# A change to a kernel

A Trainium2 kernel in Tile. Each change is traced through the code before it is run; then its result is given, and at the end why.

## The inputs

From the reference program:

~~~python
kernel_name = 'mk_sandwich_d1_jaxref_r4_72d827'
_drawn_inputs = setup_inputs
def setup_inputs(seed: int=0):
    np.random.seed(seed)
    _w = jnp.asarray
    def _L0_attn_setup():
        import jax, jax.numpy as jnp
        import numpy as np
        D_MODEL = 256
        NUM_HEADS = 16
        D_H = D_MODEL // NUM_HEADS
        BATCH, SEQ = (4, 512)
        key = jax.random.key(seed)
        kx, kq, kk, kv, ko = jax.random.split(key, 5)
        sigma = (2.0 / (D_MODEL + D_MODEL)) ** 0.5
        def trunc(k):
            return jax.random.truncated_normal(k, -3.0, 3.0, (D_MODEL, D_MODEL), dtype=jnp.float32) * sigma
        return {'x': jax.random.normal(kx, (BATCH, SEQ, D_MODEL), dtype=jnp.float32), 'Wq': trunc(kq), 'Wk': trunc(kk), 'Wv': trunc(kv), 'Wo': trunc(ko)}
    _L0_attn_in = _L0_attn_setup()
    def _L0_ffn_setup():
        import jax, jax.numpy as jnp
        import numpy as np
        ALPHA = 1.702
        LIMIT = 7.0
        TOP_K = 2
        key = jax.random.key(seed)
        ks = jax.random.split(key, 4)
        B, S, H, E, I = (2, 256, 256, 8, 512)
        return {'hidden_states': jax.random.normal(ks[0], (B, S, H), jnp.float32), 'router_weight': jax.random.normal(ks[1], (E, H), jnp.float32), 'router_bias': jnp.zeros((E,), jnp.float32), 'gate_up_proj': jax.random.normal(ks[2], (E, H, 2 * I), jnp.float32) * 0.02, 'gate_up_bias': jnp.zeros((E, 2 * I), jnp.float32), 'down_proj': jax.random.normal(ks[3], (E, I, H), jnp.float32) * 0.02, 'down_bias': jnp.zeros((E, H), jnp.float32)}
    _L0_ffn_in = _L0_ffn_setup()
    _d = {'L0_attn_x': _L0_attn_in['x'], 'L0_attn_Wq': _L0_attn_in['Wq'], 'L0_attn_Wk': _L0_attn_in['Wk'], 'L0_attn_Wv': _L0_attn_in['Wv'], 'L0_attn_Wo': _L0_attn_in['Wo'], 'L0_ffn_router_weight': _L0_ffn_in['router_weight'], 'L0_ffn_router_bias': _L0_ffn_in['router_bias'], 'L0_ffn_gate_up_proj': _L0_ffn_in['gate_up_proj'], 'L0_ffn_gate_up_bias': _L0_ffn_in['gate_up_bias'], 'L0_ffn_down_proj': _L0_ffn_in['down_proj'], 'L0_ffn_down_bias': _L0_ffn_in['down_bias']}
    _x0 = _d['L0_attn_x']
    _d['L0_attn_x'] = jax.random.normal(jax.random.fold_in(jax.random.key(seed), 1), (8, 1024, 256), dtype=_x0.dtype)
    del _x0
    return _d
def setup_inputs(seed=0):
    import zlib
    import numpy as np
    out = dict(_drawn_inputs(seed))
    spreads = {'L0_ffn_router_bias': (0.0, 0.486),
     'L0_ffn_gate_up_bias': (0.0, 0.1),
     'L0_ffn_down_bias': (0.0, 0.1)}
    factors = {}
    for name, (base, spread) in spreads.items():
        noise = np.random.default_rng([zlib.crc32(name.encode()), seed]).standard_normal(out[name].shape)
        drawn = base * np.exp(spread * noise) if base else spread * noise
        out[name] = jnp.asarray(drawn.astype(out[name].dtype))
    for name, factor in factors.items():
        out[name] = (out[name] * factor).astype(out[name].dtype)
    return out
~~~

## The kernel

This version passes the check below. Parts that the changes do not touch are left out, as marked.

~~~python
import itertools
from collections import deque
from contextlib import ExitStack
import concourse.bass as bass
import concourse.tile as tile
from concourse import mybir
from concourse.bass import ds, ts
from concourse.masks import make_identity
from concourse._compat import with_exitstack
F32 = mybir.dt.float32
AF = mybir.ActivationFunctionType
ALU = mybir.AluOpType
AX = mybir.AxisListType
PSUM = bass.MemoryType.PSUM
P = 128
# ... lines 16 to 19 left out
def piece(pe=0.0, dve=0.0, act=0.0, pool=0.0, after=0):
    return (pe, dve, act, pool), after
class Job:
    def __init__(self, gen, now):
        self.gen = gen
        self._next(now)
    def _next(self, now):
        got = next(self.gen, None)
        self.done = got is None
# ... lines 29 to 55 left out
):
    nc = tc.nc
    B, S, D = x.shape
    H = 16
    DH = D // H
    HS = 32
    HG = P // HS
    NG = H // HG
    VS = DH + 1
    KT = D // P
    NB = S // P
    QC = 512
    NC = S // QC
# ... lines 69 to 71 left out
    TB = 512
    NT = B * S // TB
    NTB = TB // P
    I32 = mybir.dt.int32
    TOPK = 2
    TS = 256
    TN = TS // P
    R = B * S + TS
# ... lines 80 to 82 left out
    NTILES = FULL + HALVES
# ... lines 84 to 91 left out
    small = ctx.enter_context(tc.tile_pool(name="small", bufs=4))
# ... lines 93 to 120 left out
    before = const.tile([P, P], F32, name="before")
# ... lines 122 to 144 left out
    wT = {
# ... lines 146 to 154 left out
    routed = []
# ... lines 156 to 177 left out
    def load_x(b):
        xt = x_buffer(f"x_{b}")[:, : NB * D].rearrange("p (n d) -> p n d", n=NB)
        for t in range(NB // NTB):
            nc.sync.dma_start(out=xt[:, ts(t, NTB), :], in_=x_t[b * (NB // NTB) + t])
        return xt
    xs = {0: load_x(0)}
# ... lines 184 to 203 left out
    def loaded(ap, most, engine=mybir.EngineType.SP):
# ... lines 205 to 208 left out
    def slot_rows(at, n=TN):
        return xs_dram[ds(at, n * P), :].rearrange("(n p) d -> p n d", p=P)
    def blocks(i):
        return TN if i < FULL else 1
    def fill_tails():
# ... lines 214 to 217 left out
        for e in range(E):
            at = loaded(itail[0:1, e : e + 1], E * R)
            apart(nc.sync.dma_start(out=slot_rows(at), in_=zeros), "xs")
    LATE = 4
# ... lines 222 to 231 left out
    def table(nr):
        yield piece(dve=0.8)
# ... lines 234 to 237 left out
        most = taken
# ... lines 239 to 242 left out
        else:
            spare = tp.tile([P, KT, QC], F32, tag="aT0", name=f"spare_{nr}")
            most = spare[:, 1, 5 * NTILES - E : 5 * NTILES]
# ... lines 246 to 259 left out
        yield piece(dve=0.6)
        nf = tp.tile([P, NT + 1, E], F32, tag="nf", name=f"nf_{nr}")
        nc.vector.tensor_copy(nf, ni)
        yield piece(dve=0.7)
        if not first_ones:
            over = spare[:, 0, : NT * E].rearrange("p (r e) -> p r e", e=E)
# ... lines 266 to 284 left out
        yield piece(pe=0.6, dve=0.2, after=3 if first_ones else 5)
        ps = bank([P, 3], F32, name=f"segps_{nr}")
# ... lines 287 to 295 left out
        yield piece(pe=0.3, dve=0.9, after=2)
        ps = bank([P, 3], F32, name=f"firstps_{nr}")
# ... lines 298 to 314 left out
        at = tp.tile([P, 1], F32, tag="at", name=f"at_{nr}")
# ... lines 316 to 320 left out
        yield piece(dve=1.0)
# ... lines 322 to 328 left out
        if not first_ones:
            yield piece(dve=0.9)
            nc.vector.tensor_tensor(alone[:, 1:2], at, ends[:, 1:2], ALU.add)
            left = spare[:, 1, :NTILES]
# ... lines 333 to 340 left out
        yield piece(pe=0.5, dve=0.6, after=2 if first_ones else 5)
        ps = bank([P, 2, NTILES], F32, name=f"tabps_{nr}")
# ... lines 343 to 431 left out
        yield piece(dve=0.2)
# ... lines 433 to 436 left out
        yield piece(pool=1.1, after=1)
# ... lines 438 to 453 left out
    tp = ctx.enter_context(tc.tile_pool(name="tables", bufs=1))
# ... lines 455 to 461 left out
    with ExitStack() as attn:
        ap0 = attn.enter_context(tc.tile_pool(name="attn0", bufs=1))
        ap1 = attn.enter_context(tc.tile_pool(name="attn1", bufs=1))
# ... lines 465 to 467 left out
        fourth.append(attn.enter_context(tc.tile_pool(name="ps_c", bufs=1, space=PSUM)))
        NU = 3
        vps, qPs, kPs = [], [], []
        uns, xnTs = {}, {}
        for i in range(2):
            vps.append(ap1.tile([P, NB, H * VS + HS - VS], F32, name=f"vpad{i}"))
        for i in range(NU):
            qPs.append(ap1.tile([P, S], F32, name=f"qP{i}"))
            kPs.append(ap1.tile([P, S], F32, name=f"kP{i}"))
        mxs = [ap1.tile([P, HG, NB, 3], F32, name=f"mx{i}") for i in range(2)]
        nm = ap1.tile([P, HS], F32, name="nm")
        def fill(i):
            in_order(nc.gpsimd.memset(qPs[i], 0.0))
            in_order(nc.gpsimd.memset(kPs[i], 1.0))
# ... lines 482 to 494 left out
        def begin():
# ... lines 496 to 513 left out
            xnTs[0] = ap0.tile([P, KT, S], F32, tag="xnT", name="xnT_0")
# ... lines 515 to 521 left out
            def apply(t, mv, rstd):
# ... lines 523 to 531 left out
                for n in range(NTB):
                    of = xt[:, t * NTB + n, :]
                    if n % 2 and t == 0:
                        ln_apply(xn[:, n, :], of, mv, rstd, n)
                    else:
                        nc.scalar.activation(
                            xn[:, n, :], of, AF.Identity,
# ... lines 539 to 541 left out
            for name in ("q", "k"):
                uns[0, 0, name] = ap0.tile(
                    [P, S], F32, tag=f"un{name}", name=f"un{name}_0_0"
                )
            fill(0)
            got = all_of(steps[0])
            for kt in range(KT):
# ... lines 549 to 551 left out
            xn = apply(0, *got)
            got = all_of(steps[1])
            for kt in range(KT):
                weights("k", wr["k"], kt)
            for kt in range(KT):
                turn_x(0, 0, xn, kt)
            xn = apply(1, *got)
            for t in range(NC):
                if t:
                    for kt in range(KT):
# ... lines 562 to 564 left out
                spread(0, ts(t, QC))
            for mx in mxs:
                in_order(nc.gpsimd.memset(mx, NEG))
# ... lines 568 to 570 left out
            for i in range(1, NU):
                fill(i)
            return wr
        def others(wr):
# ... lines 575 to 582 left out
            for name in ("v", "o"):
                for kt in range(KT):
# ... lines 585 to 587 left out
            ps = bank([P, KT, E], F32, name="rps")
            for kt in range(KT):
                nc.tensor.transpose(ps[:, kt, :], rwr[:, ts(kt, P)], ident[:E, :E])
# ... lines 591 to 596 left out
            nc.vector.tensor_scalar(bias[:, :, FT:], bias[:, :, FT:], 1.0, None, ALU.add)
            nc.sync.dma_start(
                out=bias_dram[:, :, : 2 * FT].rearrange("e p c -> p e c"), in_=bias
            )
            for e in range(E):
# ... lines 602 to 629 stand in the diff
                    vps[b % 2][:, ts(n2, 2), : H * VS].rearrange(
                        "p n (h c) -> p n h c", c=VS
                    )[:, :, :, :DH],
                    ps.rearrange("p n (h d) -> p n h d", d=DH),
                )
        def project_chunk(b, g2, name, c):
            ps = bank([P, QC], F32, name=f"pj{name}_{b}_{g2}_{c}")
            for kt in range(KT):
                nc.tensor.matmul(
                    ps, lhsT=wT[name][:, kt, ts(g2, P)], rhs=xnTs[b][:, kt, ts(c, QC)],
                    start=(kt == 0), stop=(kt == KT - 1),
                )
            nc.scalar.copy(uns[b, g2, name][:, ts(c, QC)], ps)
        def project(b, g2):
            for name in ("q", "k"):
                uns[b, g2, name] = ap0.tile(
# ... lines 646 to 652 stand in the diff
            row = qPs[u % NU].rearrange("(h r) (a n s) -> h r a n s", r=HS, n=TN, s=D)
            for a in range(S // (TN * D) if u >= NU else 0):
                nc.sync.dma_start(out=row[:, DH, a], in_=zeros[:HG, :, :D])
            for name, dsts in (("q", qPs), ("k", kPs)):
                for hh in range(HG):
                    nc.sync.dma_start(
                        out=dsts[u % NU][ds(hh * HS, DH), cols],
                        in_=uns[b, g // 2, name][ds((g % 2 * HG + hh) * DH, DH), cols],
                    )
        n = QC // P
# ... lines 663 to 688 stand in the diff
            mx = mxs[u % 2]
            edges = {}
            def rows():
                yield piece(dve=0.3)
                nc.vector.tensor_reduce(
                    nm.rearrange("p (h i) -> p h i", i=NB), mx, AX.X, ALU.max, negate=True,
# ... lines 695 to 697 left out
                for s in range(P // HS):
                    nc.vector.transpose(nmT[:, ts(s, HS)], nm[ts(s, HS), :])
                yield piece()
                for hh in range(HG):
                    nc.sync.dma_start(
                        out=qP[hh * HS + DH : hh * HS + DH + 1, :].rearrange(
                            "o (i q) -> o i q", q=P
                        ),
                        in_=nmT[ts(hh, NB), :],
                    )
            left = [K + NB // 2]
            def counted_off():
                left[0] -= 1
                if not left[0]:
                    rows_of[u] = start(urgent, rows())
            def pair_of_heads(k, pair):
                kind, tiles = MAXIMA[k]
                ps = ps_a.tile([P, 2, QC], F32, tag="a", name=f"sa_{u}_{k}_{pair}")
                blocks = ps.rearrange("p h (b k) -> p h b k", k=P)
                heads = ts(pair, 2)
                def score(hh, part):
                    i, c, w = tiles[part]
                    at = sum(t[2] for t in tiles[:part])
                    r = ds((2 * pair + hh) * HS, HS)
                    nc.tensor.matmul(
                        ps[:, hh, ds(at, w)], lhsT=qP[r, ts(i, P)], rhs=kP[r, ds(c * QC, w)],
# ... lines 724 to 730 stand in the diff
                    i, c, w = tiles[0]
                    if kind == EDGE:
                        nc.vector.tensor_reduce(
                            mx[:, heads, i, 0:1], ps[:, :, : 3 * P], AX.X, ALU.max
                        )
                    elif kind == WHOLE:
                        nc.vector.tensor_reduce(mx[:, heads, i, 2:3], ps, AX.X, ALU.max)
                    elif w == P:
                        nc.vector.tensor_reduce(
                            mx[:, heads, tiles[1][0], 0:1], ps[:, :, P : 3 * P], AX.X, ALU.max
                        )
                    else:
                        nc.vector.tensor_reduce(
                            mx[:, heads, i : tiles[1][0] + 1 : n, 0], blocks[:, :, 0:4:2, :],
                            AX.X, ALU.max,
                        )
# ... lines 747 to 758 stand in the diff
                    edges[i] = ap2.tile([P, HG, 2, P], F32, tag="edge", name=f"edge_{u}_{i}")
                return edges[i]
            def masked_edges(i):
                d = edges.pop(i)
                yield piece(pool=1.25)
                in_order(nc.gpsimd.affine_select(
                    out=d, in_=d, compare_op=ALU.is_ge, fill=NEG,
# ... lines 766 to 776 stand in the diff
        def values_tiles(u):
            b, g = divmod(u, NG)
            qP, kP, vp = qPs[u % NU], kPs[u % NU], vps[b % 2]
            state = {}
            def pair_of_heads(k, pair, own):
                if k not in state:
                    state[k] = ptp.tile([P, HG, QC], F32, tag="pT", name=f"pT_{u}_{k}")
                pT = state[k]
                if own:
                    both = ps_a.tile([P, 2, QC], F32, tag="a", name=f"sb_{u}_{k}_{pair}")
                    banks = [both[:, hh, :] for hh in range(2)]
                else:
                    banks = [
                        bank([P, QC], F32, name=f"sb_{u}_{k}_{2 * pair + hh}") for hh in range(2)
                    ]
                def score(hh, at, j, q0, w):
                    r = ds((2 * pair + hh) * HS, HS)
                    nc.tensor.matmul(
                        banks[hh][:, ds(at, w)], lhsT=kP[r, ts(j, P)], rhs=qP[r, ds(q0, w)],
                        start=True, stop=True,
# ... lines 797 to 805 stand in the diff
                        nc.scalar.activation(pT[:, ts(pair, 2), :], both, AF.Exp)
                        return
                    for hh in range(2):
                        nc.scalar.activation(pT[:, 2 * pair + hh, :], banks[hh], AF.Exp)
                return scores, exps
            def masked(k):
                at = 0
                for _, j, q0, w in CELLS[k]:
                    if q0 == j * P:
                        d = state[k][:, :, ds(at, P)]
                        in_order(nc.gpsimd.affine_select(
                            out=d, in_=d, compare_op=ALU.is_ge, fill=0.0,
                            base=0, pattern=[[0, HG], [1, P]], channel_multiplier=-1,
                        ))
                    at += w
            def weighted(part):
                base, width = PARTS[part]
                cells = []
                for k in range(K):
                    at = 0
                    for of, j, q0, w in CELLS[k]:
                        if of == part:
                            cells.append((k, at, j, q0 - base, w))
                        at += w
                cells.sort(key=lambda cell: cell[2:])
                av = bank([P, width], F32, name=f"av_{u}_{part}")
                for nth, (k, at, j, q0, w) in enumerate(cells):
                    for hh in range(HG):
                        nc.tensor.matmul(
                            av[ds(hh * HS, HS), ds(q0, w)],
                            lhsT=vp[:, j, ds((g * HG + hh) * VS, HS)],
                            rhs=state[k][:, hh, ds(at, w)],
# ... lines 838 to 840 left out
                for k in list(state):
                    if k < last or last == K - 1:
                        del state[k]
                def turned():
                    if not part:
                        while divided and not divided[-1][0]:
                            emit(urgent, divided[-1][1])
# ... lines 848 to 854 stand in the diff
                        mark[1] = start(urgent, normalize(u, chunks, avs_of[0], mark))
                return turned, (width, sum(w for *_, w in cells))
            return pair_of_heads, masked, weighted
        avs_of, divided, added = [None], [], set()
        aTs, finishes, turned_x = {}, [], set()
        def normalize(u, chunks, avs, mark):
            b, g = divmod(u, NG)
            for c in chunks:
                if (b, c) not in aTs:
                    pool, tag = (ap2, "aT") if b % 2 else (tp, f"aT{c}")
                    aTs[b, c] = pool.tile([P, KT, QC], F32, tag=tag, name=f"aT_{b}_{c}")
            yield piece(dve=0.25)
            nb = QC // HS
            ph = avs.rearrange("p (c s r) -> p c s r", c=NC, r=HS)[
                :, chunks[0] : chunks[-1] + 1
            ]
            rec = ap2.tile([P, NC, nb], F32, tag="rec", name=f"rec_{u}_{chunks[0]}", bufs=1)
# ... lines 872 to 874 left out
            pk = ap2.tile([P, QC], F32, tag="pk", name=f"pk_{u}_{chunks[0]}", bufs=1)
            rec, ph = rec.unsqueeze(3), ph[:, :, :, :DH]
            if len(chunks) < NC:
                ph = ph.to_broadcast([P, NC, nb, DH])
            put = nc.gpsimd.tensor_tensor(
                pk.rearrange("p (s c d) -> p c s d", c=NC, d=DH), ph,
                rec.to_broadcast([P, NC, nb, DH]), ALU.mult,
# ... lines 882 to 888 stand in the diff
            for c in chunks:
                for hh in range(HG):
                    nc.sync.dma_start(
                        out=aTs[b, c][ds((g % 2 * HG + hh) * DH, DH), g // 2, :],
                        in_=avn[ds(hh * HS + c * DH, DH), :],
                    )
            if g == NG - 1:
                for c in chunks:
                    finishes.append(start(back, finish(b, c)))
        def finish(b, c):
            last = b == B - 1
            aT = aTs.pop((b, c))
            nth = b * NC + c
            while nth > 1 and nth - 2 not in turned_x:
                yield piece(after=1)
            copy = nc.vector.tensor_copy if last and c == 0 else nc.scalar.copy
            y = ap2.tile([P, NTB, D], F32, tag="y", name=f"y_{b}_{c}")
            for n2 in range(NTB // 2):
                yield piece(pe=1.75, act=0.6, after=0 if n2 else 2)
                ps = bank([P, 2, D], F32, name=f"yps_{b}_{c}_{n2}")
                for k in range(2):
                    for kt in range(KT):
                        nc.tensor.matmul(
                            ps[:, k, :], lhsT=aT[:, kt, ts(n2 * 2 + k, P)], rhs=wT["o"][:, kt, :],
                            start=(kt == 0), stop=(kt == KT - 1),
                        )
                copy(y[:, ts(n2, 2), :], ps)
            yield piece(after=1)
# ... lines 917 to 920 left out
            for n in range(NTB):
                add = (y[:, n, :], y[:, n, :], xs[b][:, c * NTB + n, :], ALU.add)
# ... lines 923 to 930 left out
            added.add(nth)
            yield piece(after=2)
            nc.sync.dma_start(out=x1_dram[b * NC + c], in_=y)
            while nth > 1 and not finishes[nth - 2].done:
                yield piece(after=1)
            yield from route(nth, y, last)
        def normed(dst, src):
            mv, rstd = yield from ln_steps(src, NTB)
            yield piece(dve=0.2, after=2)
# ... lines 940 to 944 left out
            for n in range(NTB):
                yield piece(act=0.55, after=0 if n else 1)
                nc.scalar.activation(
                    dst[:, n, :D], src[:, n, :], AF.Identity,
# ... lines 949 to 954 stand in the diff
                yield from normed(xn, x1)
            else:
                mv, rstd = yield from ln_steps(x1, NTB)
                for n in range(NTB):
                    yield piece(pool=1.25)
# ... lines 960 to 965 stand in the diff
                ps = bank([P, NTB, P], F32, name=f"x2ps_{t}_{kt}")
                for n in range(NTB):
                    nc.tensor.transpose(ps[:, n, :], xn[:, n, ts(kt, P)], ident)
                nc.scalar.copy(xT[:, kt, :], ps.rearrange("p n c -> p (n c)"))
            yield piece(pe=0.6, act=0.3, after=1 + 2 * more)
            ps = bank([P, P], F32, name=f"lpsT_{t}")
            for kt in range(KT):
                for n in range(NTB):
                    nc.tensor.matmul(
# ... lines 975 to 980 stand in the diff
            lps = bank([P, NTB, HS], F32, name=f"lps_{t}")
            nc.tensor.transpose(lps.rearrange("p n r -> p (n r)"), lgT, ident)
            lg = ap2.tile([P, NTB, E], F32, tag="lg", name=f"lg_{t}")
            nc.vector.tensor_tensor(lg, lps[:, :, :E], rbias, ALU.add)
            yield piece(dve=0.4)
            mx = small.tile([P, NTB], F32, tag="lmx", name="lmx")
            nc.vector.tensor_reduce(mx, lg, AX.X, ALU.max)
            nc.vector.tensor_tensor(
                lg, lg, mx.unsqueeze(2).to_broadcast([P, NTB, E]), ALU.subtract
            )
            yield piece(act=0.25, after=1)
# ... lines 992 to 995 left out
            yield piece(dve=0.6, after=1)
            sm = small.tile([P, NTB], F32, tag="lsm", name="lsm")
            nc.vector.tensor_reduce(sm, sc, AX.X, ALU.add)
            nc.vector.reciprocal(sm, sm)
            nc.vector.tensor_tensor(
                sc, sc, sm.unsqueeze(2).to_broadcast([P, NTB, E]), ALU.mult
            )
# ... lines 1003 to 1008 stand in the diff
            nc.vector.tensor_tensor(gt, s_j, s_e, ALU.is_gt)
            nc.vector.tensor_tensor(ge, s_j, s_e, ALU.is_ge)
            for nth, (dst, with_it, op) in enumerate((
                (gt, upper, ALU.mult), (ge, lower, ALU.mult), (ge, gt, ALU.add),
# ... lines 1013 to 1020 stand in the diff
            for r in range(TOPK):
                nc.vector.tensor_scalar(is_r[:, r], rank, float(r), None, ALU.is_equal)
            nc.vector.tensor_scalar(chosen, rank, float(TOPK), None, ALU.is_lt)
            yield piece(pe=0.6, dve=0.2, after=1 + 4 * more)
# ... lines 1025 to 1035 left out
            nth = len(routed)
            routed.append(t)
            so_far = counts[:, nth, :]
            for n in range(NTB):
                nc.vector.tensor_tensor(slot[:, n, :], slot[:, n, :], so_far, ALU.add)
                after = counts[:, nth + 1, :]
                if n + 1 < NTB:
                    after = small.tile([P, E], F32, tag="after", name="after")
                nc.vector.tensor_tensor(after, so_far, counted[:, 1, n, :], ALU.add)
                so_far = after
            for of, dst in ((slot, slots), (sc, chosen_w)):
                yield piece(dve=0.6)
                pick = ap2.tile([P, TOPK, NTB, E], F32, tag="pick", name=f"pick_{t}")
                nc.vector.tensor_tensor(
                    pick, is_r, of.unsqueeze(1).to_broadcast([P, TOPK, NTB, E]), ALU.mult
                )
                if dst is slots:
                    sf = ap2.tile([P, TOPK, NTB], F32, tag="sf", name=f"sf_{t}")
                    nc.vector.tensor_reduce(sf, pick, AX.X, ALU.add)
                    nc.vector.tensor_copy(slots[:, t], sf)
                else:
                    nc.vector.tensor_reduce(chosen_w[:, t], pick, AX.X, ALU.add)
# ... lines 1058 to 1063 left out
            nc.vector.tensor_reduce(xn[:, :, D + 1], first_of, AX.X, ALU.add)
            for r in range(TOPK):
                for n in range(NTB):
                    yield piece(pool=1.1, after=0 if last and (n or r) else 1)
# ... lines 1068 to 1073 left out
                    apart(put, "xs")
# ... lines 1075 to 1079 left out
        urgent, due, back = [], [], []
        rows_of = {}
        now = 0
        credit = [0.0] * 4
        def start(kind, gen):
            job = Job(gen, now)
            kind.append(job)
            return job
        def emit(kind, job):
# ... lines 1089 to 1134 stand in the diff
                    emit(kind, job)
        early = {}
        def load_early():
            flat = x_buffer("early")
            for i in range(IN_X):
                early[i] = flat[:, ts(i, XS)].rearrange("p (n d) -> p n d", n=TN)
                at = loaded(tables[NT - LATE][:, 1, i : i + 1], E * R)
                ahead_of(nc.sync.dma_start(out=early[i], in_=slot_rows(at)), "xs")
        engines = mybir.EngineType
        with tc.manual_schedule(
# ... lines 1145 to 1151 stand in the diff
                emit(due, more)
            jobs["v"] = start(due, values(0))
            UNITS = B * NG
            first, second = None, None
            behind, evacs = deque(), deque()
            def weights_due(s):
                while behind and behind[0][0] <= s:
                    _, of, part = behind.popleft()
# ... lines 1160 to 1167 stand in the diff
            for s in range(UNITS * K + LAG):
                u, k = divmod(s, K)
                u2, k2 = divmod(s - LAG, K)
                if k == 0:
                    first = maxima_tiles(u) if u < UNITS else None
                if k2 == 0:
# ... lines 1174 to 1202 stand in the diff
                a = [first[0](k, pair) for pair in range(2)] if first else []
# ... lines 1204 to 1235 stand in the diff
                else:
# ... lines 1237 to 1242 stand in the diff
            weights_due(UNITS * K + LAG)
            evacuate()
            fourth.clear()
            free[0] = True
    def pool(name, bufs, **where):
        return ctx.enter_context(
            tc.tile_pool(name=name, bufs=bufs, reuse_waits="tile", **where)
# ... lines 1250 to 1257 left out
    def first_weights(i):
        tab = tables[NT - LATE if i < EARLY else NT]
        e = loaded(tab[:, 0, i : i + 1], E - 1)
        wg = m3.tile([P, KT, 2 * FF], F32, tag="wg", name=f"wg_{i}")
# ... lines 1262 to 1265 left out
    def load_tile(i):
        tab = tables[NT - LATE if i < EARLY else NT]
        xs_sb = early.pop(i, None)
        if xs_sb is None:
            at = loaded(tab[:, 1, i : i + 1], E * R)
            xs_sb = m4.tile([P, TN, XD], F32, tag="xs", name=f"xs_{i}")
            n = blocks(i)
            load = nc.sync.dma_start(out=xs_sb[:, :n, :], in_=slot_rows(at, n))
            if i < EARLY:
                ahead_of(load, "xs")
        if i not in begun:
            first_weights(i)
        e, wg = begun.pop(i)
# ... lines 1279 to 1288 left out
    def turned(i, xs_sb):
        ps = ps_x.tile([P, KT, TS], F32, tag="x", name=f"xtps_{i}")
        nb = blocks(i)
        for kt in range(KT):
            for n in range(nb):
                nc.tensor.transpose(ps[:, kt, ts(n, P)], xs_sb[:, n, ts(kt, P)], ident)
        xT = m2.tile([P, KT, TS], F32, tag="xsT", name=f"xsT_{i}")[:, :, : nb * P]
        nc.scalar.copy(xT, ps[:, :, : nb * P])
        far = m4.tile([P, TN], F32, tag="far", name=f"far_{i}")[:, :nb]
        xs_sb = xs_sb[:, :nb, :]
        nc.vector.tensor_scalar(
            far, xs_sb[:, :, D], float(B * S * TOPK), float(i * (TS + 1)), ALU.is_ge, ALU.mult
# ... lines 1301 to 1306 left out
        return xT
    def quarter(i, f, xT, wg, bs, act):
        w = blocks(i) * P
        ps = ps_gu.tile([P, 2, TS], F32, tag="gu", name=f"gu_{i}_{f}")
        for half in range(2):
            for kt in range(KT):
                nc.tensor.matmul(
                    ps[:, half, :w],
                    lhsT=wg[:, kt, ds(half * FF + f * P, P)],
                    rhs=xT[:, kt, :],
                    start=(kt == 0), stop=(kt == KT - 1),
                )
            if half == 0 and i + AHEAD < EARLY:
                pump(0.6, 0.0, 0.6, 0.35)
        gt = m3.tile([P, TS], F32, tag="gate", name=f"gate_{i}_{f}")[:, :w]
        nc.vector.tensor_scalar(gt, ps[:, 0, :w], bs[:, f : f + 1], LIMIT, ALU.add, ALU.min)
        sg = m3.tile([P, TS], F32, tag="sig", name=f"sig_{i}_{f}")[:, :w]
        nc.scalar.activation(sg, gt, AF.Sigmoid, scale=ALPHA)
# ... lines 1325 to 1371 left out
    def both(r, final=False, own=None):
# ... lines 1373 to 1389 left out
        of = results(t * TB * TOPK)
# ... lines 1391 to 1452 left out
    def tile_alone(i):
        xs_sb, wg, bs, wd = load_tile(i)
        xT = turned(i, xs_sb)
        act = m2.tile([P, FT, TS], F32, tag="act", name=f"act_{i}")
        last = None
        for f in range(FT):
            now = quarter(i, f, xT, wg, bs, act)
# ... lines 1460 to 1467 left out
    with tc.manual_schedule(engines={engines.PE, engines.DVE, engines.Activation}):
# ... lines 1469 to 1472 left out
        for i in range(IN_X, 2 * IN_X):
            at = loaded(tables[NT - LATE][:, 1, i : i + 1], E * R)
            early[i] = m4.tile([P, TN, XD], F32, tag="xs", name=f"xs_{i}")
            ahead_of(nc.sync.dma_start(out=early[i], in_=slot_rows(at)), "xs")
        xTs = {0: turned(0, loads[0][0])}
        behind, left = None, None
        waiting = deque()
        ready = 0
# ... lines 1481 to 1493 left out
        full = -1
        for nth, i in enumerate(order):
# ... lines 1496 to 1501 left out
            xT = xTs.pop(i)
            act = m2.tile([P, FT, TS], F32, tag="act", name=f"act_{i}")
            for f in range(FT):
# ... lines 1505 to 1507 left out
                left = now_left
# ... lines 1509 to 1533 left out
            ):
                waiting.append(ready)
                ready += 1
            if waiting and len(ends) < 2:
                work = both(waiting.popleft())
                next(work)
                wait = 2 if full < FULL - 3 else 1.5 if full < FULL - 1 else 1.625
                ends.append((full + wait, work))
            behind = lower_half(i, act, wd, bs, i == order[-1])
# ... lines 1543 to 1545 left out
        while ends and ends[0][1] in stepped:
            an_end(NTILES)
        later = {*again, *waiting}
# ... lines 1549 to 1561 left out
        for r in [*waiting, *range(ready, NT)]:
# ... lines 1563 to 1571 left out
_OUTS = [((8, 1024, 256), "float32")]
def kernel(**inputs):
# ... lines 1574 to 1580 left out
    for name in _INS:
        a = _np.ascontiguousarray(inputs[name])
        arrays[f"in_{name}_dram"] = a
        args.append(
            nc.dram_tensor(
# ... lines 1586 to 1588 left out
    for i, (shape, dtype) in enumerate(_OUTS):
        dt = _mybir.dt.from_np(_np.dtype(dtype))
        args.append(nc.dram_tensor(f"out_{i}_dram", shape, dt, kind="ExternalOutput").ap())
# ... lines 1592 to 1594 left out
    got = tuple(r.results[0][f"out_{i}_dram"] for i in range(len(_OUTS)))
    return got[0]
~~~

## The check

Each version is built for the chip and then run in the instruction-level simulator with its race detector on. The run must end, and the outputs must be finite and agree with the reference within bounds. A version can fail by a data race, a semaphore race, a deadlock, NaN or inf, wrong values, a read of memory that it has not written, or a refusal by the build. The simulator fills memory that was never written with NaN and refuses most reads of bytes that still belong to an earlier tile. Tile gives a tile its slot at its first write; tiles of one tag take their slots in the order in which the code first writes them, while other ready work may be reordered; a deadlock over slots is found when the kernel is built. The race detector takes semaphore waits and drains, with what follows from them, as order. Queue order serves between TensorE's matmuls and transposes, except in the row-tile case below; on another engine it does not order a compute instruction's write after an earlier compute instruction's read, whatever the distance. It also counts as data races, when nothing orders them, two engines on one PSUM bank and 32-partition quadrant, reads included; two matmuls from different row tiles of one tiling mode into one bank and quadrant; and two Pool instructions in which different Q7 cores both read or both write the same 16 partitions, the cores being counted from each operand's start partition. A wait on an engine's compute instruction covers its earlier compute instructions. Most reads of SBUF or PSUM bytes last written under another tensor's name are refused, padding included.

## Change 1, to the kernel above

~~~diff
--- before.py
+++ after.py
@@ -602,28 +602,35 @@
                 nc.sync.dma_start(
                     out=bias_dram[e, :, 2 * FT :], in_=down_b[e].partition_broadcast(P)
                 )
-        def prep(b):
+        def prep(b, until):
+            while b not in xs:
+                yield piece(after=1)
             xt = xs[b]
-            xnT = ap0.tile([P, KT, S], F32, tag="xnT", name=f"xnT_{b}")
-            xnTs[b] = xnT
             for t in range(NB // NTB):
                 mv, rstd = yield from ln_steps(xt[:, ts(t, NTB), :], NTB)
                 xn = ap3.tile([P, NTB, D], F32, tag="xn", name=f"xn_{b}_{t}")
                 for n in range(NTB):
                     yield piece(pool=1.25)
                     ln_apply(xn[:, n, :], xt[:, t * NTB + n, :], mv, rstd, n, nc.gpsimd)
+                while not until.done:
+                    yield piece(after=1)
+                if not t:
+                    xnTs[b] = xnT = ap0.tile([P, KT, S], F32, tag="xnT", name=f"xnT_{b}")
                 for kt in range(KT):
                     yield piece(pe=0.5, act=0.6, after=0 if kt else 2)
                     turn_x(b, t, xn, kt)
+                turned_xn[b] += 1
+        turned_xn = {0: NC}
         def values(b):
-            xnT = xnTs[b]
             for n2 in range(NB // 2):
+                while turned_xn[b] <= n2 * 2 // NTB:
+                    yield piece(after=1)
                 yield piece(pe=1.75, act=0.6, after=0 if n2 else 1)
                 ps = bank([P, 2, D], F32, name=f"vps_{b}_{n2}")
                 for k in range(2):
                     for kt in range(KT):
                         nc.tensor.matmul(
-                            ps[:, k, :], lhsT=xnT[:, kt, ts(2 * n2 + k, P)], rhs=wT["v"][:, kt, :],
+                            ps[:, k, :], lhsT=xnTs[b][:, kt, ts(2 * n2 + k, P)], rhs=wT["v"][:, kt, :],
                             start=(kt == 0), stop=(kt == KT - 1),
                         )
                 nc.scalar.copy(
@@ -646,7 +653,9 @@
                     [P, S], F32, tag=f"un{name}", name=f"un{name}_{b}_{g2}"
                 )
                 for c in range(NC):
-                    yield piece(pe=1.75, act=0.6, after=0 if c else 1)
+                    while turned_xn[b] <= c:
+                        yield piece(after=1)
+                    yield piece(pe=1.75, act=0.6)
                     project_chunk(b, g2, name, c)
         def spread(u, cols=slice(0, S)):
             b, g = divmod(u, NG)
@@ -663,26 +672,26 @@
         assert n == 4 and NC == 2
         WHOLE, EDGE, TWO = range(3)
         MAXIMA = [
-            (EDGE, [(3, 0, QC)]), (TWO, [(1, 0, 2 * P), (5, 1, 2 * P)]), (EDGE, [(7, 1, QC)]),
-            (WHOLE, [(4, 0, QC)]), (TWO, [(0, 0, P), (2, 0, 3 * P)]), (WHOLE, [(5, 0, QC)]),
+            (TWO, [(1, 0, 2 * P), (5, 1, 2 * P)]), (EDGE, [(3, 0, QC)]), (EDGE, [(7, 1, QC)]),
+            (WHOLE, [(4, 0, QC)]), (WHOLE, [(5, 0, QC)]), (TWO, [(0, 0, P), (2, 0, 3 * P)]),
             (TWO, [(4, 1, P), (6, 1, 3 * P)]), (WHOLE, [(6, 0, QC)]), (WHOLE, [(7, 0, QC)]),
         ]
         K = len(MAXIMA)
         LAG = K + 2
-        PARTS = [(0, QC), (QC, 2 * P), (QC + 2 * P, 2 * P)]
+        PARTS = [(0, QC), (QC, 2 * P), (QC + 2 * P, P), (QC + 3 * P, P)]
         CELLS = [
             [(0, 1, P, 3 * P), (0, 3, 3 * P, P)],
             [(0, 2, 2 * P, 2 * P), (0, 0, 0, 2 * P)],
             [(0, 0, 2 * P, 2 * P), (1, 4, 4 * P, 2 * P)],
             [(1, 5, 5 * P, P), (1, 0, 4 * P, 2 * P), (1, 1, 4 * P, P)],
             [(1, 1, 5 * P, P), (1, 2, 4 * P, 2 * P), (1, 3, 4 * P, P)],
-            [(1, 3, 5 * P, P), (2, 7, 7 * P, P), (2, 6, 6 * P, 2 * P)],
-            [(2, 0, 6 * P, 2 * P), (2, 1, 6 * P, 2 * P)],
-            [(2, 2, 6 * P, 2 * P), (2, 3, 6 * P, 2 * P)],
-            [(2, 4, 6 * P, 2 * P), (2, 5, 6 * P, 2 * P)],
+            [(1, 3, 5 * P, P), *((2, j, 6 * P, P) for j in (6, 0, 1))],
+            [(2, j, 6 * P, P) for j in (2, 3, 4, 5)],
+            [(3, j, 7 * P, P) for j in (7, 0, 1, 2)],
+            [(3, j, 7 * P, P) for j in (3, 4, 5, 6)],
         ]
         assert len(CELLS) == K and all(sum(w for *_, w in cells) == QC for cells in CELLS)
-        ends_at = {max(k for k in range(K) if p in {c[0] for c in CELLS[k]}): p for p in range(3)}
+        ends_at = {max(k for k in range(K) if p in {c[0] for c in CELLS[k]}): p for p in range(len(PARTS))}
         def maxima_tiles(u):
             b, g = divmod(u, NG)
             qP, kP = qPs[u % NU], kPs[u % NU]
@@ -724,7 +733,9 @@
                         start=True, stop=True,
                     )
                 scores = [
-                    [lambda hh=hh, part=part: score(hh, part) for hh in range(2)]
+                    (tiles[part][2], [
+                        lambda hh=hh, part=part: score(hh, part) for hh in range(2)
+                    ])
                     for part in range(len(tiles))
                 ]
                 def reduce():
@@ -747,12 +758,10 @@
                 def copies():
                     i, c, w = tiles[0]
                     if kind == EDGE:
-                        nc.scalar.copy(of_edge(i - 2)[:, heads, 1, :], blocks[:, :, 3, :])
-                    elif kind == TWO and w == P:
-                        nc.scalar.copy(of_edge(i)[:, heads], blocks[:, :, 0:4:3, :])
+                        nc.scalar.copy(of_edge(3)[:, heads, i // n, :], blocks[:, :, 3, :])
                     elif kind == TWO:
-                        for t, at in zip(tiles, (1, 3)):
-                            nc.scalar.copy(of_edge(t[0])[:, heads, 0, :], blocks[:, :, at, :])
+                        at = slice(0, 4, 3) if w == P else slice(1, 4, 2)
+                        nc.scalar.copy(of_edge(i)[:, heads], blocks[:, :, at, :])
                 return scores, reduce, copies
             def of_edge(i):
                 if i not in edges:
@@ -766,11 +775,12 @@
                     base=0, pattern=[[0, HG], [0, 2], [-1, P]], channel_multiplier=1,
                 ))
                 yield piece(dve=1.2, after=1)
-                nc.vector.tensor_reduce(mx[:, :, i : i + 3 : 2, 1], d, AX.X, ALU.max)
+                by = n if i % 2 else 2
+                nc.vector.tensor_reduce(mx[:, :, i : i + by + 1 : by, 1], d, AX.X, ALU.max)
                 counted_off()
             def done(k):
                 kind, tiles = MAXIMA[k]
-                for i in {1: [1], 2: [5], 4: [0], 6: [4]}.get(k, []):
+                for i in {0: [1], 2: [3], 5: [0], 6: [4]}.get(k, []):
                     start(urgent, masked_edges(i))
                 counted_off()
             return pair_of_heads, done
@@ -797,9 +807,9 @@
                     )
                 scores, at = [], 0
                 for _, j, q0, w in CELLS[k]:
-                    scores.append([
+                    scores.append((w, [
                         lambda hh=hh, a=(at, j, q0, w): score(hh, *a) for hh in range(2)
-                    ])
+                    ]))
                     at += w
                 def exps():
                     if own:
@@ -848,7 +858,7 @@
                         avs_of[0] = ap2.tile([P, S], F32, tag="avs", name=f"avs_{u}", bufs=1)
                     nc.vector.transpose(avs_of[0][:, ds(base, width)], av)
                     credit[1] -= 0.2 + width / 960
-                    if part == 2 or not part and g == NG - 1:
+                    if part == len(PARTS) - 1 or not part and g == NG - 1:
                         chunks = (0, 1) if g < NG - 1 else (min(part, 1),)
                         mark = [False, None]
                         divided.append(mark)
@@ -882,7 +892,7 @@
             )
             in_order(put)
             mark[0] = True
-            yield piece(dve=0.65, after=1)
+            yield piece(dve=0.65, after=3)
             avn = ap2.tile([P, QC], F32, tag="avn", name=f"avn_{u}_{chunks[0]}", bufs=1)
             nc.vector.transpose(avn, pk)
             yield piece(after=1)
@@ -949,6 +959,7 @@
                     bias=shift[:, n : n + 1], scale=rstd[:, n : n + 1],
                 )
             yield piece(after=1)
+        passed = {"xT": 0, "gt": 0}
         def route(t, x1, last):
             xn = ap2.tile([P, NTB, XD], F32, tag="xn2", name=f"xn2_{t}")
             if t >= NT - TN - 1:
@@ -960,6 +971,8 @@
                     ln_apply(xn[:, n, :D], x1[:, n, :], mv, rstd, n, nc.gpsimd)
             turned_x.add(t)
             more = 1 if last else 0
+            while passed["xT"] < t:
+                yield piece(after=1)
             xT = ap2.tile([P, KT, TB], F32, tag="xT", name=f"xT_{t}", bufs=1)
             for kt in range(KT):
                 yield piece(pe=0.5, act=0.6, after=0 if kt else 2)
@@ -975,6 +988,7 @@
                         ps[ds(n * HS, HS), :], lhsT=rw32[:, kt, :], rhs=xT[:, kt, ts(n, P)],
                         start=(kt == 0), stop=(kt == KT - 1),
                     )
+            passed["xT"] += 1
             lgT = ap2.tile([P, P], F32, tag="lgT", name=f"lgT_{t}")
             nc.scalar.copy(lgT, ps)
             yield piece(pe=0.2, dve=0.2, after=1 + more)
@@ -1003,6 +1017,8 @@
             rank = ap2.tile([P, NTB, E], F32, tag="rank", name=f"rank_{t}")
             s_j = sc.unsqueeze(2).to_broadcast([P, NTB, E, E])
             s_e = sc.unsqueeze(3).to_broadcast([P, NTB, E, E])
+            while passed["gt"] < t:
+                yield piece(after=1)
             gt = ap2.tile([P, NTB, E, E], F32, tag="gt", name=f"gt_{t}", bufs=1)
             ge = ap2.tile([P, NTB, E, E], F32, tag="ge", name=f"ge_{t}", bufs=1)
             yield piece(dve=0.85)
@@ -1013,8 +1029,9 @@
             )):
                 yield piece(pool=0.8, after=0 if nth else 1)
                 in_order(nc.gpsimd.tensor_tensor(dst, dst, with_it, op))
-            yield piece(dve=0.45, after=1)
+            yield piece(dve=0.45, after=3)
             nc.vector.tensor_reduce(rank, ge, AX.X, ALU.add)
+            passed["gt"] += 1
             yield piece(dve=0.5)
             is_r = ap2.tile([P, TOPK, NTB, E], F32, tag="is_r", name=f"is_r_{t}")
             chosen = ap2.tile([P, NTB, E], F32, tag="chosen", name=f"chosen_{t}")
@@ -1089,46 +1106,58 @@
             job.run(now)
             if job.done:
                 kind.remove(job)
-        def candidates():
-            for kind in (urgent, due[:1], back):
+        def candidates(large=False):
+            later = large and ("p1" not in jobs or jobs["p1"].done)
+            for kind in (urgent, back, due[:3]) if later else (urgent, due[:3], back):
                 for job in list(kind):
                     yield (due if kind is not urgent and kind is not back else kind), job
         def earn(*us):
             for i, more in enumerate(us):
                 credit[i] = min(credit[i] + more, 1.3 if i in (0, 3) else 0.9)
-        def affordable(least, most):
-            for kind, job in candidates():
-                if job.ready <= now and least <= job.cost[0] <= most and all(
-                    not cost or has >= 0 or (kind is urgent and not i)
+        def affordable(least, most, short, over):
+            for kind, job in candidates(least >= 1.0):
+                if job.ready <= now and least <= job.cost[0] <= most and job.cost[1] <= short and all(
+                    not cost or has >= 0 or (kind is urgent and not i) or (over and not i % 2)
                     for i, (cost, has) in enumerate(zip(job.cost, credit))
                 ):
                     return kind, job
-        def spend(least=0.0, most=9.0):
-            found = affordable(least, most)
+        def spend(least=0.0, most=9.0, short=9.0, over=False):
+            found = affordable(least, most, short, over)
             if found:
                 kind, job = found
                 found = job.cost
+                import sys as _s
+                if job.cost[0]: _s.stderr.write(f"   PE {job.cost[0]} {'urg' if kind is urgent else 'due' if kind is due else 'back'} {job.gen.__qualname__.split('.')[-1]}\n")
                 for i, cost in enumerate(job.cost):
                     credit[i] -= cost
                 emit(kind, job)
             return found
-        def pump(*us, most=9.0, big=False):
+        def fill(most=0.0, short=9.0):
             nonlocal now
+            while spend(most=most, short=short):
+                pass
+            now += 1
+        def pump(*us):
             earn(*us)
-            if big:
-                spend(least=0.1, most=0.6)
-                spend(least=1.0)
-                most = 0.29
-            while True:
-                got = spend(most=most)
-                if not got:
-                    break
-                if got[0] >= 0.3 and most <= 1.0:
-                    most = min(most, 0.29)
-            now += 1
-        def finish_by(*jobs):
-            while not all(job.done for job in jobs):
-                emit(due, due[0])
+            fill(most=9.0)
+        large, jobs, xs_wanted = [0.0], {}, [1]
+        def load_next_x():
+            b = xs_wanted[0]
+            if b < B and b not in xs and (b < 3 or (b - 3) * NC + 1 in added):
+                xs[b] = load_x(b)
+        def finish_by(*names):
+            for name in names:
+                while not jobs[name].done:
+                    import sys as _s
+                    _s.stderr.write(f"FORCED {name}\n")
+                    first = jobs.get("x") if name in ("p0", "v") else None
+                    if not first or first.done:
+                        emit(due, jobs[name])
+                    elif xs_wanted[0] in xs:
+                        emit(due, first)
+                    else:
+                        emit(back, back[0])
+                        load_next_x()
         def finish_all():
             while urgent or due or back:
                 for kind, job in candidates():
@@ -1145,7 +1174,6 @@
             engines={engines.PE, engines.DVE, engines.Activation, engines.SP}
         ):
             free[0] = False
-            jobs = {}
             wr = begin()
             more = start(due, others(wr))
             for _ in range(2 * KT):
@@ -1160,8 +1188,6 @@
                     turned, (_, columns) = of[2](part)
                     evacs.append(turned)
                     credit[0] -= 0.1 + columns / 600
-            def free_x(b):
-                return b < 2 or (b - 2) * NC + 1 in added
             def evacuate():
                 while evacs:
                     evacs.popleft()()
@@ -1174,29 +1200,29 @@
                     second = values_tiles(u2) if u2 >= 0 else None
                 if first:
                     b, g = divmod(u, NG)
-                    if k == 2 and g == 1:
-                        finish_by(jobs["v"], jobs["p1"])
-                    if k == 2 and g < NG - 1:
+                    if k == 4 and g == 1:
+                        finish_by("v", "p1")
+                    if k == (4 if g == 1 else 2) and g < NG - 1:
                         spread(u + 1)
-                    if k == 2 and g == 1 and b + 1 < B:
-                        while not free_x(b):
-                            emit(back, back[0])
-                        if b + 1 not in xs:
-                            xs[b + 1] = load_x(b + 1)
-                        jobs["x"] = start(due, prep(b + 1))
+                    if k == 0 and g == 1 and b + 1 < B:
+                        turned_xn[b + 1] = 0
+                        jobs["x"] = start(due, prep(b + 1, jobs["p1"]))
+                    if k == 4 and g == 1 and b + 1 < B:
+                        jobs["v"] = start(due, values(b + 1))
                     if k == 4 and g == 0:
                         jobs["p1"] = start(due, project(b, 1))
                     if k == 4 and g == 2 and b + 1 < B:
                         jobs["p0"] = start(due, project(b + 1, 0))
-                    if b + 1 < B and b + 1 not in xs and (g or k > 4) and free_x(b):
-                        xs[b + 1] = load_x(b + 1)
-                    if k == K - 4 and g == NG - 1 and b + 1 < B:
-                        jobs["v"] = start(due, values(b + 1))
+                        due.insert(0, due.pop())
+                    xs_wanted[0] = b + 1
+                    if g or k > 4:
+                        load_next_x()
                     if k == K - 2 and g == NG - 1 and b + 1 < B:
-                        finish_by(jobs["p0"])
+                        finish_by("p0")
                         spread(u + 1)
                 if second and k2 == 0:
                     while not rows_of[u2].done:
+                        _s.stderr.write(f"FORCED rows\n")
                         emit(urgent, rows_of[u2])
                 if u == UNITS - 1 and not early and NT - LATE in known:
                     load_early()
@@ -1204,32 +1230,52 @@
                 v = [second[0](k2, pair, not first) for pair in (1, 0)] if second else []
                 low = [*(a[0][0] if a else []), *(v[1][0] if v else [])]
                 high = [*(v[0][0] if v else []), *(a[1][0] if a else [])]
-                for strips in itertools.zip_longest(high, low, fillvalue=[]):
-                    for heads in strips:
-                        for score in heads:
-                            score()
-                us = 2.05
+                strips, at = [deque(high), deque(low)], [0, 0]
+                while any(strips):
+                    of = min((of for of in range(2) if strips[of]), key=lambda of: at[of])
+                    columns, heads = strips[of].popleft()
+                    at[of] += columns
+                    for score in heads:
+                        score()
+                us, rate = 2.0, 0.8
+                import sys as _s
+                _s.stderr.write(f"STEP {s} u {u} k {k} routed {len(routed)} turned {len(turned_x)} due {len(due)} back {len(back)} urg {len(urgent)} credit {[round(c,1) for c in credit]} large {round(large[0],2)} due0 {due[0].gen.__qualname__.split(chr(46))[-1] if due else None}\n")
                 kind = MAXIMA[k][0] if first else WHOLE
                 of_dve = {WHOLE: 1.22, EDGE: 0.98, TWO: 0.72}[kind]
                 of_act = 1.2 + {WHOLE: 0.0, EDGE: 0.36, TWO: 0.65}[kind]
                 evacuate()
+                if a and v:
+                    earn(0.0, us - of_dve, us - of_act, us - 0.35)
+                    fill(short=0.7)
                 for pair in range(2):
                     if v:
                         v[pair][1]()
                     if a:
                         a[pair][1]()
                         a[pair][2]()
-                    if not pair and a and v:
-                        pump(0.0, us - of_dve, us - of_act, us - 0.35, most=0.0)
                 if second:
                     second[1](k2)
                     if k2 in ends_at:
                         behind.append((s + 1, second, ends_at[k2]))
                 if first:
                     first[1](k)
+                weighing = bool(behind) and behind[0][0] <= s
                 weights_due(s)
                 if a and v:
-                    pump(2 * us - 2.07, us - of_dve, us - of_act, us - 0.35, most=0.6, big=True)
+                    earn(0.0, us - of_dve, us - of_act, us - 0.35)
+                    large[0] = min(large[0] + (0.0 if weighing else rate), 1.5)
+                    if not weighing and large[0] >= 0.5 and spend(1.0, over=True):
+                        large[0] -= 1
+                        weighing = True
+                    left = full = 0.6 if weighing else 0.9
+                    while True:
+                        got = spend(0.1, left, over=True)
+                        if not got:
+                            break
+                        left -= got[0]
+                    if not weighing and left > full - 0.4 and large[0] > -1 and spend(1.0, over=True):
+                        large[0] -= 1
+                    fill()
                 elif a:
                     pump(1.6, 1.2, 1.2, 1.6)
                     pump(0.0, 1.2, 1.2, 1.6)
@@ -1237,6 +1283,7 @@
                     pump(1.2, 2.0, 0.8, 1.4)
                 if s == UNITS * K + 3 and not early:
                     while NT - LATE not in known:
+                        _s.stderr.write(f"FLUSH {s}\n")
                         emit(back, back[0])
                     load_early()
             evacuate()
~~~

### Trace

1. Hunks in order.
- `prep`: waits for `xs[b]`, allocates `xnT` (`ap0`, bufs=1, tag "xnT") only after `until.done`, counts `turned_xn[b]`.
- `values`, `project`: gated on `turned_xn`, read `xnTs[b]` late.
- `MAXIMA` reordered; `PARTS` four parts; `CELLS` 5 to 8 recut; `ends_at` over four parts.
- `scores` carry a width; `copies` use new edge keys; `masked_edges` uses stride `by`; `done` has a new map.
- `turned`: last part is `len(PARTS) - 1`; `after` values change.
- `route`: `passed` gates before tags "xT", "gt", "ge" (bufs=1).
- Scheduler: `due[:3]`, new `fill`, `load_next_x`, `finish_by` by name, stderr prints.
- Main loop: job starts move, `values(b + 1)` from g=3, k=5 to g=1, k=4; strips merged by columns; new spending.

2. Edges. k0 is TWO `[(1,0,256),(5,1,256)]`: `slice(1, 4, 2)` takes blocks 1 and 3, the diagonals of query blocks 1 and 5. Key 1, `by = 4`, `mx[:, :, 1:6:4, 1]` gives 1, 5. k1 and k2 are EDGE 3 and 7: `i // n` gives 0 and 1 under key 3, popped at k=2, `3:8:4` gives 3, 7. k5 `[(0,0,128),(2,0,384)]`: blocks 0 and 3, `0:3:2` gives 0, 2. k6 gives 4, 6. All eight diagonals are written, both halves of each edge tile before its `affine_select`. `left = K + NB // 2 = 13` equals 9 calls in `done` plus 4 in `masked_edges`.

3. Edge slots. First writes: key 1 at k0, key 3 at k1, key 0 at k5, key 4 at k6. The urgent jobs start at k0, k2, k5, k6, so two tiles overlap, keys 1 and 3 or keys 0 and 4. The bufs of `ap2` are left out.

4. Cells. Part 2 (query block 6) needs j 0..6: k5 has 6, 0, 1 and k6 has 2..5. Part 3 needs 0..7: k7 has 7, 0, 1, 2 and k8 has 3..6. Every row sums to 512. `ends_at = {2:0, 5:1, 6:2, 8:3}`. `masked` hits `q0 == j * P` for (6, 6P) at column 128 of k5 and (7, 7P) at column 0 of k7. The `start` flags and `last` of `weighted` are left out; all cells of the new parts have `q0 - base = 0`, width 128. With `g == NG - 1`, parts 0 and 3 call `normalize` with chunks (0,) and (1,). Coverage holds.

5. Strips. Each `score(hh, ...)` writes `ps[:, hh]` or `banks[hh]`, one bank per head row tile within a step. Merging by columns alters issue order only, and every strip is emitted before `exps` and `reduce`.

6. `xnT`. The slot of `xnT_b` is read by `project(b, 0)`, `project(b, 1)` and `values(b)`. `prep(b + 1)` gates only on p1, through `while not until.done`. Is `values(b)` emitted by then? For b ≥ 1, `values(b)` starts at (b−1, g1, k4) and is forced by `finish_by("v", "p1")` only at (b, g1, k4), while prep starts at k0. It has had about 32 steps in `due[:3]` with four large pieces. A batch holds 16 large pieces (4 each for p0, p1, values, and 4 in `finish`) over 36 steps at rate 0.8, so it is done in practice. For b=0, `values(0)` stands ahead of p1 in `due`, and `affordable` takes the first ready job of equal cost; besides, prep needs `ln_steps` and four Pool pieces after step 9 before the gate. The risk is a build deadlock and is small.

7. `vps`. `values(b + 1)` writes `vps[(b + 1) % 2]`, last read by batch b−1. Its last unit is u = 4b−1, with k2=8 at s = 9u+8+11 = 36b+10, and `weighted(3)` at s+1 = 36b+11. `values(b + 1)` starts at s = 9(4b+1)+4 = 36b+13. The reads are emitted two steps before the job exists, and these are tiles whose dependences Tile tracks. In the other direction, batch b first reads `vp` in `weighted(0)` of u=4b: k2=2 at 36b+13, pushed as `s + 1`, run at 36b+14. `finish_by("v", ...)` at 36b+13 forces `values(b)` before `jobs["v"]` is replaced. One step of margin closes it.

8. `uns` and `spread`. p1 of batch b starts at g0 k4 and takes the "unq"/"unk" slots; `spread(u + 1)` for g=1 read the old tiles at g0 k2. For g=2, `spread` now runs at g1 k4 after `finish_by`. For g=3 it runs at g2 k2, before p0 of b+1 starts at g2 k4. `qPs[(u+1) % 3]` was last read by unit u−2, whose scores end at 9(u−2)+19 = 9u+1, before k=2. The row DMAs for unit u+1 follow its maxima, after its spread.

9. `xs`. Old: load b+1 when `b < 2 or (b - 2) * NC + 1 in added`. New, with b' = b+1: `b' < 3 or (b' - 3) * NC + 1 in added`, the same condition. `xs_wanted` is set after the `finish_by("v")` of g1 k4, and equals b+1 since g0. There `jobs["x"]` is `prep(b + 1)`, whose gate `until` is p1. If `values(b)` were unfinished and p1 too, `emit(due, first)` would spin on prep for ever. Step 6 shows `values(b)` finished long before, so the loop is skipped. At `finish_by("p0")` p1 is done and prep can advance; `back[0]` is used only when x is still unloaded.

10. Names. `fill` is redefined in the scope of `fill(i)`, and `begin()` calls `fill(0)` and `for i in range(1, NU): fill(i)` after the redefinition. Both `def fill` stand at the same indent inside `with ExitStack() as attn`, so `begin` reaches the new one. `fill(0)` is `most=0`: `spend` finds no job, `now` advances. No memset of `qPs[i]` to 0.0 or `kPs[i]` to 1.0 is emitted. `jobs` is defined before, so Python raises nothing.

11. Who else writes those rows? `spread` writes rows `hh*32 .. hh*32+15` of `qP` and `kP`, and row 16 of `qP` with zeros only `if u >= NU`. `rows` writes row 16 of `qP` after the maxima. The first score reads `lhsT=qP[r, ts(i, P)], rhs=kP[r, ...]` with `r = ds(... * HS, HS)`, 32 rows. For u=0, k=0, rows 16..31 of each head in `qP0` and `kP0` have no printed writer. The lines after `fill`, 482 to 494, are left out, and any rest of its body goes with it. The tiles have a slot from the spread DMAs, but those rows are unwritten when the matmul reads them at s=0.

12. Other names. `_s` in the main loop is imported at s=0, before the uses at s ≥ 11. `route` gates advance in t order, since `finish` holds nth until nth−2 is done and t−1 does not depend on t.

13. Weighing. The lost memsets are certain on every schedule and are met at the first score matmul, provided the build completes. The `ap1` bytes may never have been written, so they either draw a refusal as an unwritten read or enter as NaN into the scores, `mx`, and `Exp`. If they overlay an earlier tile, the read is refused. The forecast is a read of unwritten memory, with NaN as the second choice. The prints are debug output on a version meant to be right.

Verdict before the run: it reads memory that it has not written, or goes out of bounds (chance of passing: 4 in 100).

### Result

The version read memory that it had not written, or went out of bounds.

~~~text
RuntimeError: Attempt to read data for sbuf tensor qP0_167 (id: 35) accessed memory that's partially uninitialized
~~~

## Trying a fix

Steps 10 and 11 found this. The message's `qP0_167` is `qPs[0]`; "partially" fits rows `spread` writes beside rows it leaves. Repair: give the scheduler's helper its own name at its definition and three calls, since left-out lines may call the memset `fill`.

~~~diff
--- before.py
+++ after.py
@@ -1133,5 +1133,5 @@
                 emit(kind, job)
             return found
-        def fill(most=0.0, short=9.0):
+        def spend_all(most=0.0, short=9.0):
             nonlocal now
             while spend(most=most, short=short):
@@ -1140,5 +1140,5 @@
         def pump(*us):
             earn(*us)
-            fill(most=9.0)
+            spend_all(most=9.0)
         large, jobs, xs_wanted = [0.0], {}, [1]
         def load_next_x():
@@ -1247,5 +1247,5 @@
                 if a and v:
                     earn(0.0, us - of_dve, us - of_act, us - 0.35)
-                    fill(short=0.7)
+                    spend_all(short=0.7)
                 for pair in range(2):
                     if v:
@@ -1276,5 +1276,5 @@
                     if not weighing and left > full - 0.4 and large[0] > -1 and spend(1.0, over=True):
                         large[0] -= 1
-                    fill()
+                    spend_all()
                 elif a:
                     pump(1.6, 1.2, 1.2, 1.6)
~~~

`fill(0)` and `fill(i)` in `begin` reach the memsets again, so every row of `qPs` and `kPs` is written before the first score. No tile or byte is added. What remains are the other doubts: the single `xnT` slot gated only on p1, a `finish_by("v", "p1")` that could spin, and edge slots of unknown count. The counts of steps 2, 4, 7 and 8 hold, so a pass is likely. Chance of passing: 84 in 100.

The patched version passed the check.

The pass confirms that the renamed helper gives `fill(0)` and `fill(i)` back their memsets; the patched version was not run on a chip. The patch cures the fault, adds no order and takes back no line of the change in substance. That left-out lines call the memset `fill` was a guess, marked as such. The run does not prove the `xnT` gate or the `finish_by` loop safe for other schedules. The stderr prints remain to be removed.

## Why change 1 failed

The deciding rule is the check's own, for a matmul's operands as here: memory that was never written may not be read. In the passing kernel the memsets of `qPs[i]` and `kPs[i]` that `begin()` makes through `fill(i)` covered the 32 rows that each head's matmul contracts over.

The results on a chip would be harmed, as the code shows: stale bytes would enter the scores in place of the zeros of `qP` and the ones of `kP` that carry the negated maximum.

The trace in hindsight. The forecast was right: steps 10 and 11 decided it. The refusal settles step 13's doubt between an unwritten read and NaN. The patched version keeps the lines behind the edge-slot doubt (step 3), the `xnT` gate (step 6) and the `finish_by` spin (step 9), and it built and ran, so none of them struck in the simulator. Step 3 rested on the left-out bufs of `ap2`, step 4 on the left-out `start` flags, step 11 on the left-out lines after `fill`, and steps 6 and 9 on an estimate that `values(b)` ends in time. Step 6 counted too much room there: `large[0]` grows only on a step that is not `weighing`, and the four parts of a unit make 4 of its 9 steps weigh, so in steady state only 20 of the 36 steps earn 0.8, which is 16 in all for 16 large pieces.

To carry over. When a change binds a name in a long function, by a `def` or otherwise, search that scope for the same name and see which body each older call reaches at the time it runs. If the lost body held memsets, compare the rows that later writers cover with the rows that readers take.
